# A change to a kernel

A Trainium2 kernel in Tile for eight cores. Each change is traced through the code before it is run; then its result is given, and at the end why.

## The inputs

From the reference program:

~~~python
kernel_name = 'mk_xattn_ffn_d1_seqx_r8_1b8aec'
~~~

The reference program's inputs, by name, type and shape, before any split over the cores:

~~~text
x: bfloat16 [8, 128, 512]
ctx_4096: bfloat16 [8, 128, 512]
mask_1x1xSxS2_ff0: bfloat16 [1, 1, 128, 128]
L0_xattn_q_proj_w: bfloat16 [4096, 512]
L0_xattn_k_proj_w: bfloat16 [1024, 512]
L0_xattn_v_proj_w: bfloat16 [1024, 512]
L0_xattn_o_proj_w: bfloat16 [512, 4096]
L0_xattn_q_norm_w: bfloat16 [128]
L0_xattn_k_norm_w: bfloat16 [128]
L0_ffn_w1: bfloat16 [1376, 512]
L0_ffn_w2: bfloat16 [1376, 512]
L0_ffn_w3: bfloat16 [512, 1376]
~~~

## The kernel

This version passes the check below. Lines that stand in the diff are not repeated here, as marked.

~~~python
import numpy as np
from concourse import mybir, bass
from concourse.masks import make_identity
BF = mybir.dt.bfloat16
F32 = mybir.dt.float32
I16 = mybir.dt.int16
A = mybir.AluOpType
AF = mybir.ActivationFunctionType
AX = mybir.AxisListType
CODE = [-1.0, -0.6961928009986877, -0.5250730514526367, -0.39491748809814453, -0.28444138169288635,
        -0.18477343022823334, -0.09105003625154495, 0.0, 0.07958029955625534, 0.16093020141124725,
        0.24611230194568634, 0.33791524171829224, 0.44070982933044434, 0.5626170039176941,
        0.7229568362236023, 1.0]
QS = 31377.8125
def _bf16(v):
# ... lines 16 to 33 stand in the diff
        "L0_xattn_o_proj_w": (None, ALL),
        "L0_ffn_w1": (ALL, None),
        "L0_ffn_w2": (ALL, None),
        "L0_ffn_w3": (ALL, None),
    }
def kernel(tc, ins, outs):
    nc = tc.nc
    out = outs[0]
    x_d, ctx_d = ins["x"], ins["ctx_4096"]
    mask_d = ins["mask_1x1xSxS2_ff0"]
    wq_d, wk_d = ins["L0_xattn_q_proj_w"], ins["L0_xattn_k_proj_w"]
    wv_d, wo_d = ins["L0_xattn_v_proj_w"], ins["L0_xattn_o_proj_w"]
    w1_d, w2_d, w3_d = ins["L0_ffn_w1"], ins["L0_ffn_w2"], ins["L0_ffn_w3"]
# ... lines 47 to 189 stand in the diff
        for j in range(11):
            cols = 128 if j < 10 else 96
            nc.tensor.transpose(t[0:cols, j * 64:j * 64 + 64], w3r[:, j * 128:j * 128 + cols], ident[0:64, 0:64])
        tv = t[:, 0:704].rearrange("p (j r q) -> p j q r", j=11, r=2)
        dv = w3T[:].rearrange("p j (q r) -> p j q r", r=2)
# ... lines 195 to 337 stand in the diff
~~~

## The check

Each version is built for the chip and then run in the instruction-level simulator with its race detector on. The run must end, and the outputs must be finite and agree with the reference within bounds. A version can fail by a data race, a semaphore race, a deadlock, NaN or inf, wrong values, a read of memory that it has not written, or a refusal by the build. The simulator fills memory that was never written with NaN and refuses most reads of bytes that still belong to an earlier tile. Tile gives a tile its slot at its first write; tiles of one tag take their slots in the order in which the code first writes them, while other ready work may be reordered; a deadlock over slots is found when the kernel is built. The race detector takes semaphore waits and drains, with what follows from them, as order. Queue order serves between TensorE's matmuls and transposes, except in the row-tile case below; on another engine it does not order a compute instruction's write after an earlier compute instruction's read, whatever the distance. It also counts as data races, when nothing orders them, two engines on one PSUM bank and 32-partition quadrant, reads included; two matmuls from different row tiles of one tiling mode into one bank and quadrant; and two Pool instructions in which different Q7 cores both read or both write the same 16 partitions, the cores being counted from each operand's start partition. A wait on an engine's compute instruction covers its earlier compute instructions. Most reads of SBUF or PSUM bytes last written under another tensor's name are refused, padding included.

## Change 1, to the kernel above

~~~diff
--- before.py
+++ after.py
@@ -16,18 +16,21 @@
     u = np.array([v], np.float32).view(np.uint32)
     u = (u + 0x7FFF + ((u >> 16) & 1)) & 0xFFFF0000
     return float(u.astype(np.uint32).view(np.float32)[0])
-BOUND, STEP = [], []
-_cum = -1.0
-for _i in range(15):
-    BOUND.append(float((np.float32(CODE[_i]) + np.float32(CODE[_i + 1])) * np.float32(0.5)) * QS)
-    _d = _bf16(CODE[_i + 1] - _cum)
-    STEP.append(_d)
-    _cum += _d
+BOUND = [float((np.float32(CODE[_i]) + np.float32(CODE[_i + 1])) * np.float32(0.5)) * QS for _i in range(15)]
+def _levels(ids, codes, base=0.0):
+    cum, steps = 0.0, []
+    for i, c in zip(ids, codes):
+        d = _bf16(c - base - cum)
+        steps.append((i, d))
+        cum = _bf16(cum + d)
+    return steps, cum
+POS_A, _base = _levels(range(7, 11), CODE[8:12])
+POS_B, _ = _levels(range(11, 15), CODE[12:], _base)
+NEG_A, _base = _levels(range(6, 2, -1), CODE[6:2:-1])
+NEG_B, _ = _levels(range(2, -1, -1), CODE[2::-1], _base)
 ALL = ("core_a", "core_b", "hbm")
 def input_shard_spec():
     return {
-        "x": (ALL, None, None),
-        "ctx_4096": (ALL, None, None),
         "L0_xattn_q_proj_w": (ALL, None),
         "L0_xattn_k_proj_w": (ALL, None),
         "L0_xattn_v_proj_w": (ALL, None),
@@ -47,143 +50,120 @@
     G8 = [list(range(8))]
     with tc.sbuf_pool(name="const", bufs=1) as cp, tc.sbuf_pool(name="work", bufs=2) as wp, \
             tc.psum_pool(name="ps", bufs=1) as ps:
-        x_sb = cp.tile([128, 512], BF, name="x_sb")
-        c_sb = cp.tile([128, 512], BF, name="c_sb")
-        nc.sync.dma_start(out=c_sb[:], in_=ctx_d[0])
-        nc.scalar.dma_start(out=x_sb[:], in_=x_d[0])
-        wn = cp.tile([128, 3, 512], BF, name="wn")
-        nc.vector.memset(wn[64:128, 2, :], 0.0)
-        nc.sync.dma_start(out=wn[:, 0, :], in_=w1_d[0:128, :])
-        nc.scalar.dma_start(out=wn[0:44, 1, :], in_=w1_d[128:172, :])
-        nc.scalar.dma_start(out=wn[44:128, 1, :], in_=w2_d[0:84, :])
-        nc.sync.dma_start(out=wn[0:88, 2, :], in_=w2_d[84:172, :])
-        w3n = cp.tile([128, 704], BF, name="w3n")
-        w3f = w3_d.rearrange("(p r) c -> p (r c)", r=2)
-        for j, st in enumerate((0, 704, 1408, 2048)):
-            (nc.sync if j % 2 else nc.scalar).dma_start(out=w3n[32 * j:32 * j + 32, :], in_=w3f[:, st:st + 704])
+        wT_all = cp.tile([128, 2, 8, 688], BF, name="wT_all")
+        w3_all = cp.tile([128, 8, 704], BF, name="w3_all")
+        opart = cp.tile([128, 8, 512], BF, name="opart")
+        fin_all = cp.tile([128, 2, 8, 256], BF, name="fin_all")
         wkv = cp.tile([128, 2, 512], BF, name="wkv")
         nc.sync.dma_start(out=wkv[:, 0, :], in_=wk_d[:, :])
         nc.scalar.dma_start(out=wkv[:, 1, :], in_=wv_d[:, :])
-        wq_sb = cp.tile([128, 4, 512], BF, name="wq_sb")
-        nc.sync.dma_start(out=wq_sb[:], in_=wq_d.rearrange("(a p) f -> p a f", p=128))
+        c_raw = cp.tile([128, 8, 512], BF, name="c_raw", tag="craw")
+        x_raw = cp.tile([128, 8, 512], BF, name="x_raw")
+        def load(eng, dst, src, lo, hi):
+            eng.dma_start(out=dst[:, lo:hi, :], in_=src[lo:hi].rearrange("b t f -> t b f"))
+        wn = cp.tile([128, 2240], BF, name="wn")
+        nc.gpsimd.memset(wn[64:128, 1024:1536], 0.0)
+        w3f = w3_d.rearrange("(p r) c -> p (r c)", r=2)
+        wq_sb = cp.tile([128, 4, 512], BF, name="wq_sb", tag="wqraw")
         wo_sb = cp.tile([128, 4, 512], BF, name="wo_sb")
-        nc.scalar.dma_start(out=wo_sb[:], in_=wo_d.rearrange("(a p) f -> p a f", p=128))
         mask_sb = cp.tile([128, 128], BF, name="mask_sb")
-        nc.sync.dma_start(out=mask_sb[:], in_=mask_d[0, 0])
         nw = cp.tile([128, 2], BF, name="nw")
+        x_own = cp.tile([128, 512], BF, name="x_own")
+        load(nc.sync, c_raw, ctx_d, 0, 2)
+        load(nc.scalar, x_raw, x_d, 0, 2)
+        load(nc.sync, c_raw, ctx_d, 2, 4)
+        nc.sync.dma_start(out=wn[:, 0:512], in_=w1_d[0:128, :])
+        nc.sync.dma_start(out=wn[0:44, 512:1024], in_=w1_d[128:172, :])
+        nc.sync.dma_start(out=wn[44:128, 512:1024], in_=w2_d[0:84, :])
+        nc.sync.dma_start(out=wn[0:88, 1024:1536], in_=w2_d[84:172, :])
+        for j, st in enumerate((0, 704, 1408, 2048)):
+            nc.sync.dma_start(out=wn[32 * j:32 * j + 32, 1536:2240], in_=w3f[:, st:st + 704])
         nc.sync.dma_start(out=nw[:, 0:1], in_=ins["L0_xattn_q_norm_w"].rearrange("(p o) -> p o", o=1))
         nc.sync.dma_start(out=nw[:, 1:2], in_=ins["L0_xattn_k_norm_w"].rearrange("(p o) -> p o", o=1))
+        load(nc.sync, x_raw, x_d, 2, 4)
+        nc.sync.dma_start(out=wq_sb[:], in_=wq_d.rearrange("(a p) f -> p a f", p=128))
+        nc.sync.dma_start(out=mask_sb[:], in_=mask_d[0, 0])
+        load(nc.sync, c_raw, ctx_d, 4, 8)
+        load(nc.sync, x_raw, x_d, 4, 8)
+        nc.sync.dma_start(out=wo_sb[:], in_=wo_d.rearrange("(a p) f -> p a f", p=128))
+        pid = nc.sync.partition_id()
+        nc.sync.dma_start(out=x_own[:].unsqueeze(1), in_=x_d[bass.ds(pid, 1)].rearrange("b t f -> t b f"))
         ident = cp.tile([128, 128], BF, name="ident")
         make_identity(nc, ident[:])
         ones = cp.tile([128, 1], BF, name="ones")
         nc.vector.memset(ones[:], 1.0)
         mhalf = cp.tile([128, 1], F32, name="mhalf")
         nc.vector.memset(mhalf[:], -0.5)
-        wqk = cp.tile([128, 1], F32, name="wqk")
-        nc.vector.scalar_tensor_tensor(wqk[:], nw[:, 0:1], float(np.sqrt(128.0)), nw[:, 1:2], A.mult, A.mult)
         nc.scalar.preload_act_table_set("natural_log_exp_and_others")
-        def tp_tile():
-            return ps.tile([128, 1024], BF, name="tp", tag="tp", bufs=2)
-        def mm_tile(name="mm"):
-            return ps.tile([128, 512], F32, name=name, tag="mm", bufs=6)
-        def rstd_of(mv, name):
-            r = wp.tile([128, 1], F32, name=name)
-            nc.vector.tensor_scalar(r[:], mv[:, 1:2], 1e-5, None, A.add)
-            nc.gpsimd.tensor_tensor(r[:], r[:], mhalf[:], A.pow)
-            return r
-        def transpose4(src, dst):
-            t = tp_tile()
-            for k in range(4):
-                nc.tensor.transpose(t[:, k * 128:(k + 1) * 128], src[:, k * 128:(k + 1) * 128], ident[:])
-            nc.vector.tensor_copy(dst, t[:, 0:512])
-        cT = cp.tile([128, 512], BF, name="cT")
-        transpose4(c_sb, cT[:])
-        cT_all = cp.tile([128, 8, 4, 128], BF, name="cT_all")
-        cT_flat = cT_all[:].rearrange("p r k t -> p r (k t)")
-        with tc.collective(replica_groups=G8, shared_outs=[cT_flat], sems=1) as cc:
-            cc.remote_dma_broadcast_einops(cT_flat, cT[:], remote_sem=cc.sems[0], repeat="R p f -> S p R f")
-            cc.wait_inc(cc.sems[0], 16, acquire=[cT_flat])
-        st = wp.tile([128, 6], F32, name="st")
-        nc.vector.bn_stats(st[:], x_sb[:])
-        mv = wp.tile([128, 2], F32, name="mv")
-        nc.vector.bn_aggr(mv[:], st[:])
-        rstd = rstd_of(mv, "rstd")
-        xn = cp.tile([128, 512], BF, name="xn")
-        nc.vector.tensor_scalar(xn[:], x_sb[:], mv[:, 0:1], rstd[:], A.subtract, A.mult)
-        xT = cp.tile([128, 512], BF, name="xT")
-        transpose4(xn, xT[:])
-        xT_all = cp.tile([128, 8, 4, 128], BF, name="xT_all")
-        xT_flat = xT_all[:].rearrange("p r k t -> p r (k t)")
-        with tc.collective(replica_groups=G8, shared_outs=[xT_flat], sems=1) as cc:
-            cc.remote_dma_broadcast_einops(xT_flat, xT[:], remote_sem=cc.sems[0], repeat="R p f -> S p R f")
-            cc.wait_inc(cc.sems[0], 16, acquire=[xT_flat])
-        wkvT = cp.tile([128, 4, 2, 128], BF, name="wkvT")
-        t = tp_tile()
-        for k in range(4):
-            for s in range(2):
-                nc.tensor.transpose(t[:, (k * 2 + s) * 128:(k * 2 + s + 1) * 128], wkv[:, s, k * 128:(k + 1) * 128], ident[:])
-        nc.scalar.copy(wkvT[:].rearrange("p k s d -> p (k s d)"), t[:])
-        wqT = cp.tile([128, 4, 512], BF, name="wqT")
-        for kk in range(2):
-            t = tp_tile()
-            for k in range(2):
-                for a in range(4):
-                    nc.tensor.transpose(t[:, (k * 4 + a) * 128:(k * 4 + a + 1) * 128],
-                                        wq_sb[:, a, (kk * 2 + k) * 128:(kk * 2 + k + 1) * 128], ident[:])
-            nc.scalar.copy(wqT[:, 2 * kk:2 * kk + 2, :].rearrange("p k f -> p (k f)"), t[:])
-        woT = cp.tile([128, 4, 512], BF, name="woT")
-        for hh in range(2):
-            t = tp_tile()
-            for h in range(2):
-                for oc in range(4):
-                    nc.tensor.transpose(t[:, (h * 4 + oc) * 128:(h * 4 + oc + 1) * 128],
-                                        wo_sb[:, oc, (hh * 2 + h) * 128:(hh * 2 + h + 1) * 128], ident[:])
-            nc.scalar.copy(woT[:, 2 * hh:2 * hh + 2, :].rearrange("p k f -> p (k f)"), t[:])
-        def nf4(src, nblk, segs, dst, tag):
-            n = nblk * 64
-            s3 = src.rearrange("p (b c) -> p b c", c=64)
-            am = cp.tile([128, nblk], F32, name="am" + tag)
-            nc.vector.tensor_reduce(am[:], s3, axis=AX.X, op=A.max, apply_absolute_value=True)
-            ri = cp.tile([128, nblk], F32, name="ri" + tag)
-            nc.vector.tensor_scalar(ri[:], am[:], 1e-30, 1.0 / QS, A.max, A.mult)
-            nc.vector.reciprocal(ri[:], ri[:])
-            q = cp.tile([128, nblk, 64], I16, name="q" + tag)
-            nc.vector.tensor_tensor(q[:], s3, ri[:].unsqueeze(2).to_broadcast([128, nblk, 64]), A.mult)
-            acc = [mm_tile("acc" + tag) for _ in segs]
-            for i in range(15):
-                ind = wp.tile([128, n], BF, name="ind" + tag, bufs=4)
-                nc.vector.tensor_scalar(ind[:], q[:].rearrange("p b c -> p (b c)"), BOUND[i], STEP[i], A.is_gt, A.mult)
-                for (a, b), ac in zip(segs, acc):
-                    nc.tensor.matmul(ac[:, 0:b - a], ident[:], ind[:, a:b], start=i == 0, stop=i == 14)
-            for (a, b), ac in zip(segs, acc):
-                nb = (b - a) // 64
-                nc.vector.scalar_tensor_tensor(
-                    dst[:, a:b].rearrange("p (b c) -> p b c", c=64), ac[:, 0:b - a].rearrange("p (b c) -> p b c", c=64), -1.0,
-                    am[:, a // 64:b // 64].unsqueeze(2).to_broadcast([128, nb, 64]), A.add, A.mult)
-        dq12 = cp.tile([128, 1536], BF, name="dq12")
-        nf4(wn[:].rearrange("p t f -> p (t f)"), 24, ((0, 512), (512, 1024), (1024, 1536)), dq12, "a")
-        wT_own = cp.tile([128, 344, 4], BF, name="wT_own")
+        cc_block = tc.collective(replica_groups=G8, shared_outs=[wT_all[:], w3_all[:], opart[:], fin_all[:]], sems=5)
+        with cc_block as cc:
+            _body(nc, tc, cp, wp, ps, cc, locals())
+def _body(nc, tc, cp, wp, ps, cc, env):
+    (out, wT_all, w3_all, opart, fin_all, wkv, c_raw, x_raw, wn, wq_sb, wo_sb, mask_sb, nw, x_own, ident, ones, mhalf) = (
+        env[k] for k in ("out", "wT_all", "w3_all", "opart", "fin_all", "wkv", "c_raw", "x_raw", "wn", "wq_sb", "wo_sb",
+                         "mask_sb", "nw", "x_own", "ident", "ones", "mhalf"))
+    EPS = 128 * 1e-5
+    SUM1 = 128 * 1e-5
+    def tp_tile():
+        return ps.tile([128, 1024], BF, name="tp", tag="tp", bufs=2)
+    def mm_tile(tag):
+        return ps.tile([128, 512], F32, name=tag, tag=tag, bufs=2)
+    wT_own = cp.tile([128, 344, 4], BF, name="wT_own", tag="wqraw")
+    N, NB = 2240, 35
+    def nf4_steps():
+        w3d = wn[:].rearrange("p (b c) -> p b c", c=64)
+        am = cp.tile([128, NB], F32, name="am")
+        nc.vector.tensor_reduce(am[:], w3d, axis=AX.X, op=A.max, apply_absolute_value=True)
+        ri = cp.tile([128, NB], F32, name="ri")
+        nc.vector.tensor_scalar(ri[:], am[:], 1e-30, 1.0 / QS, A.max, A.mult)
+        nc.vector.reciprocal(ri[:], ri[:])
+        q = cp.tile([128, NB, 64], I16, name="q")
+        nc.gpsimd.tensor_tensor(q[:], w3d, ri[:].unsqueeze(2).to_broadcast([128, NB, 64]), A.mult)
+        qf = q[:].rearrange("p b c -> p (b c)")
+        yield
+        accs = {}
+        lists = [("pa", A.is_gt, POS_A), ("pb", A.is_gt, POS_B), ("na", A.is_le, NEG_A), ("nb", A.is_le, NEG_B)]
+        for lv in range(4):
+            for nm, op, steps in lists:
+                if lv >= len(steps):
+                    continue
+                i, d = steps[lv]
+                t = wp.tile([128, N], BF, name="acc_" + nm if lv == 0 else "ind", bufs=1 if lv == 0 else 3)
+                nc.vector.tensor_scalar(t[:], qf, BOUND[i], d, op, A.mult)
+                if lv == 0:
+                    accs[nm] = t
+                else:
+                    nc.gpsimd.dma_start(accs[nm][:], t[:], accum_op=A.add, max_dma_last_dim=2240)
+                    if lv == len(steps) - 1 and nm in ("pb", "nb"):
+                        nc.gpsimd.dma_start(accs["pa" if nm == "pb" else "na"][:], accs[nm][:], accum_op=A.add, max_dma_last_dim=2240)
+                yield
+        dq = cp.tile([128, 2240 + 1376], BF, name="dq", tag="craw")
+        nc.vector.tensor_tensor(accs["pa"][:], accs["pa"][:], accs["na"][:], A.add)
+        yield
+        for lo, hi in ((24, 35), (0, 24)):
+            nc.vector.tensor_tensor(dq[:, lo * 64:hi * 64].rearrange("p (b c) -> p b c", c=64),
+                                    accs["pa"][:, lo * 64:hi * 64].rearrange("p (b c) -> p b c", c=64),
+                                    am[:, lo:hi].unsqueeze(2).to_broadcast([128, hi - lo, 64]), A.mult)
+            yield
+        w3r = dq[0:64, 2240:3616]
+        d3 = dq[:, 1536:2240]
+        nc.sync.dma_start(out=w3r[0:32, 0:704], in_=d3[0:32, :])
+        nc.sync.dma_start(out=w3r[0:32, 704:1376], in_=d3[32:64, 0:672])
+        nc.sync.dma_start(out=w3r[32:64, 0:32], in_=d3[32:64, 672:704])
+        nc.sync.dma_start(out=w3r[32:64, 32:736], in_=d3[64:96, :])
+        nc.sync.dma_start(out=w3r[32:64, 736:1376], in_=d3[96:128, 64:704])
         for tt in range(3):
             rows = 128 if tt < 2 else 88
             t = tp_tile()
             for k in range(4):
-                nc.tensor.transpose(t[:, k * 128:k * 128 + rows], dq12[0:rows, tt * 512 + k * 128:tt * 512 + (k + 1) * 128],
+                nc.tensor.transpose(t[:, k * 128:k * 128 + rows], dq[0:rows, tt * 512 + k * 128:tt * 512 + (k + 1) * 128],
                                     ident[0:rows, 0:rows])
             nc.vector.tensor_copy(wT_own[:, tt * 128:tt * 128 + rows, :].rearrange("p r k -> p k r"),
                                   t[:, 0:512].rearrange("p (k r) -> p k r", k=4)[:, :, 0:rows])
-        wT_all = cp.tile([128, 2, 8, 688], BF, name="wT_all")
-        wo_v = wT_own[:].rearrange("p (g c) k -> p g (c k)", g=2)
-        with tc.collective(replica_groups=G8, shared_outs=[wT_all[:]], sems=1) as cc:
-            cc.remote_dma_broadcast_einops(wT_all[:], wo_v, remote_sem=cc.sems[0], repeat="R p g c -> S p g R c")
-            cc.wait_inc(cc.sems[0], 16, acquire=[wT_all[:]])
-        dq3 = cp.tile([128, 704], BF, name="dq3")
-        nf4(w3n[:], 11, ((0, 384), (384, 704)), dq3, "b")
-        w3r = cp.tile([64, 1376], BF, name="w3r")
-        nc.sync.dma_start(out=w3r[0:32, 0:704], in_=dq3[0:32, :])
-        nc.scalar.dma_start(out=w3r[0:32, 704:1376], in_=dq3[32:64, 0:672])
-        nc.sync.dma_start(out=w3r[32:64, 0:32], in_=dq3[32:64, 672:704])
-        nc.scalar.dma_start(out=w3r[32:64, 32:736], in_=dq3[64:96, :])
-        nc.sync.dma_start(out=w3r[32:64, 736:1376], in_=dq3[96:128, 64:704])
+            yield
+        cc.remote_dma_broadcast_einops(wT_all[:], wT_own[:].rearrange("p (g c) k -> p g (c k)", g=2),
+                                       remote_sem=cc.sems[0], repeat="R p g c -> S p g R c")
+        cc.wait_inc(cc.sems[0], 16, acquire=[wT_all[:]])
         w3T = cp.tile([128, 11, 64], BF, name="w3T")
         nc.gpsimd.memset(w3T[:, 10, :], 0.0)
         t = tp_tile()
@@ -195,143 +175,244 @@
         for r in range(2):
             nc.vector.tensor_copy(dv[:, 0:10, :, r], tv[:, 0:10, :, r])
             nc.vector.tensor_copy(dv[0:96, 10, :, r], tv[0:96, 10, :, r])
-        w3_all = cp.tile([128, 8, 704], BF, name="w3_all")
-        w3T_f = w3T[:].rearrange("p j d -> p (j d)")
-        with tc.collective(replica_groups=G8, shared_outs=[w3_all[:]], sems=1) as cc:
-            cc.remote_dma_broadcast_einops(w3_all[:], w3T_f, remote_sem=cc.sems[0], repeat="R p f -> S p R f")
-            cc.wait_inc(cc.sems[0], 16, acquire=[w3_all[:]])
-        EPS = 128 * 1e-5
-        v_all = cp.tile([128, 8, 128], BF, name="v_all")
-        kT_all = cp.tile([128, 8, 128], BF, name="kT_all")
-        kn = cp.tile([128, 8, 128], BF, name="kn")
-        ssk = cp.tile([128, 8], F32, name="ssk")
-        rk = cp.tile([128, 8], F32, name="rk")
-        junk = cp.tile([128, 128], BF, name="junk")
-        for half in range(2):
-            kvp = []
-            for pr in range(2):
-                t = mm_tile("kv")
-                kvp.append(t)
-                for i in range(2):
-                    b = half * 4 + pr * 2 + i
-                    for k in range(4):
-                        nc.tensor.matmul(t[:, i * 256:(i + 1) * 256], cT_all[:, b, k, :],
-                                         wkvT[:, k, :, :].rearrange("p s d -> p (s d)"), start=k == 0, stop=k == 3)
-                    nc.scalar.activation(junk[:], t[:, i * 256:i * 256 + 128], AF.Square, accum_out=ssk[:, b:b + 1])
-                nc.vector.tensor_copy(v_all[:, half * 4 + pr * 2:half * 4 + pr * 2 + 2, :],
-                                      t[:].rearrange("p (b s d) -> p b s d", b=2, s=2)[:, :, 1, :])
-            hs = slice(half * 4, half * 4 + 4)
-            nc.vector.tensor_scalar(rk[:, hs], ssk[:, hs], EPS, None, A.add)
-            nc.scalar.activation(rk[:, hs], rk[:, hs], AF.Ln)
-            nc.scalar.activation(rk[:, hs], rk[:, hs], AF.Exp, scale=-0.5)
+        yield
+        cc.remote_dma_broadcast_einops(w3_all[:], w3T[:].rearrange("p j d -> p (j d)"), remote_sem=cc.sems[1],
+                                       repeat="R p f -> S p R f")
+        cc.wait_inc(cc.sems[1], 16, acquire=[w3_all[:]])
+    nf4 = nf4_steps()
+    def fill(n=1):
+        for _ in range(n):
+            next(nf4, None)
+    wkvT = cp.tile([128, 4, 2, 128], BF, name="wkvT")
+    t = tp_tile()
+    for k in range(4):
+        for s in range(2):
+            nc.tensor.transpose(t[:, (k * 2 + s) * 128:(k * 2 + s + 1) * 128], wkv[:, s, k * 128:(k + 1) * 128], ident[:])
+    nc.scalar.copy(wkvT[:].rearrange("p k s d -> p (k s d)"), t[:])
+    wqT = cp.tile([128, 4, 512], BF, name="wqT")
+    def wq_transposed():
+        for kk in range(2):
+            t = tp_tile()
+            for k in range(2):
+                for a in range(4):
+                    nc.tensor.transpose(t[:, (k * 4 + a) * 128:(k * 4 + a + 1) * 128],
+                                        wq_sb[:, a, (kk * 2 + k) * 128:(kk * 2 + k + 1) * 128], ident[:])
+            nc.scalar.copy(wqT[:, 2 * kk:2 * kk + 2, :].rearrange("p k f -> p (k f)"), t[:])
+    woT = cp.tile([128, 4, 512], BF, name="woT")
+    def wo_transposed():
+        for hh in range(2):
+            t = tp_tile()
+            for h in range(2):
+                for oc in range(4):
+                    nc.tensor.transpose(t[:, (h * 4 + oc) * 128:(h * 4 + oc + 1) * 128],
+                                        wo_sb[:, oc, (hh * 2 + h) * 128:(hh * 2 + h + 1) * 128], ident[:])
+            nc.scalar.copy(woT[:, 2 * hh:2 * hh + 2, :].rearrange("p k f -> p (k f)"), t[:])
+    wqk = cp.tile([128, 1], F32, name="wqk")
+    nc.vector.scalar_tensor_tensor(wqk[:], nw[:, 0:1], float(np.sqrt(128.0)), nw[:, 1:2], A.mult, A.mult)
+    v_all = cp.tile([128, 8, 128], BF, name="v_all")
+    kT_all = cp.tile([128, 8, 128], BF, name="kT_all")
+    kn = cp.tile([128, 8, 128], BF, name="kn")
+    ssk = cp.tile([128, 8], F32, name="ssk")
+    rk = cp.tile([128, 8], F32, name="rk")
+    junk = cp.tile([128, 128], BF, name="junk")
+    def kv_half(half):
+        cT = cp.tile([128, 4, 4, 128], BF, name="cT", tag="cT", bufs=2)
+        kvp = []
+        for pr in range(2):
+            t = tp_tile()
+            for i in range(2):
+                for k in range(4):
+                    nc.tensor.transpose(t[:, (i * 4 + k) * 128:(i * 4 + k + 1) * 128],
+                                        c_raw[:, half * 4 + pr * 2 + i, k * 128:(k + 1) * 128], ident[:])
+            nc.scalar.copy(cT[:, pr * 2:pr * 2 + 2, :, :].rearrange("p b k t -> p (b k t)"), t[:])
+        for pr in range(2):
+            t = mm_tile("qp")
+            kvp.append(t)
+            for i in range(2):
+                b = half * 4 + pr * 2 + i
+                for k in range(4):
+                    nc.tensor.matmul(t[:, i * 256:(i + 1) * 256], cT[:, pr * 2 + i, k, :],
+                                     wkvT[:, k, :, :].rearrange("p s d -> p (s d)"), start=k == 0, stop=k == 3)
+                nc.scalar.activation(junk[:], t[:, i * 256:i * 256 + 128], AF.Square, accum_out=ssk[:, b:b + 1])
+            nc.vector.tensor_copy(v_all[:, half * 4 + pr * 2:half * 4 + pr * 2 + 2, :],
+                                  t[:].rearrange("p (b s d) -> p b s d", b=2, s=2)[:, :, 1, :])
+        hs = slice(half * 4, half * 4 + 4)
+        nc.vector.tensor_scalar(rk[:, hs], ssk[:, hs], EPS, None, A.add)
+        nc.scalar.activation(rk[:, hs], rk[:, hs], AF.Ln)
+        nc.scalar.activation(rk[:, hs], rk[:, hs], AF.Exp, scale=-0.5)
+        for i in range(4):
+            b = half * 4 + i
+            nc.vector.tensor_scalar(kn[:, b, :], kvp[i // 2][:, (i % 2) * 256:(i % 2) * 256 + 128], rk[:, b:b + 1], None, A.mult)
+        t = tp_tile()
+        for i in range(4):
+            nc.tensor.transpose(t[:, i * 128:(i + 1) * 128], kn[:, half * 4 + i, :], ident[:])
+        nc.vector.tensor_scalar(kT_all[:, hs, :].rearrange("p b t -> p (b t)"), t[:, 0:512], wqk[:], None, A.mult)
+    mv_all = cp.tile([128, 8, 2], F32, name="mv_all")
+    epsq = cp.tile([128, 8], F32, name="epsq")
+    xTs = {}
+    def x_half(half):
+        xT = cp.tile([128, 4, 4, 128], BF, name="xT", tag="xT", bufs=2)
+        xTs[half] = xT
+        for pr in range(2):
+            t = tp_tile()
+            for i in range(2):
+                b = half * 4 + pr * 2 + i
+                st = wp.tile([128, 6], F32, name="st")
+                nc.vector.bn_stats(st[:], x_raw[:, b, :])
+                nc.vector.bn_aggr(mv_all[:, b, :], st[:])
+                xn = wp.tile([128, 512], BF, name="xn")
+                nc.vector.tensor_scalar(xn[:], x_raw[:, b, :], mv_all[:, b, 0:1], None, A.subtract)
+                for k in range(4):
+                    nc.tensor.transpose(t[:, (i * 4 + k) * 128:(i * 4 + k + 1) * 128], xn[:, k * 128:(k + 1) * 128], ident[:])
+            nc.vector.tensor_copy(xT[:, :, pr * 2:pr * 2 + 2, :].rearrange("p k b t -> p b k t"),
+                                  t[:].rearrange("p (b k t) -> p b k t", b=2, k=4))
+        hs = slice(half * 4, half * 4 + 4)
+        nc.vector.tensor_scalar(epsq[:, hs], mv_all[:, hs, 1], 1e-5, EPS, A.add, A.mult)
+    qT = cp.tile([128, 4, 8, 128], BF, name="qT")
+    g_all = cp.tile([128, 8, 4], F32, name="g_all")
+    gi_all = cp.tile([128, 8, 4], F32, name="gi_all")
+    lnq = cp.tile([128, 8, 4], F32, name="lnq")
+    def q_half(half):
+        hs = slice(half * 4, half * 4 + 4)
+        xT = xTs[half]
+        ssp = ps.tile([128, 512], F32, name="ssp", tag="tp", bufs=2)
+        for h in range(4):
+            t = mm_tile("qp")
+            for k in range(4):
+                nc.tensor.matmul(t[:], wqT[:, k, h * 128:(h + 1) * 128], xT[:, k, :, :].rearrange("p b t -> p (b t)"),
+                                 start=k == 0, stop=k == 3)
+            nc.scalar.copy(qT[:, h, hs, :].rearrange("p b t -> p (b t)"), t[:])
+            sq = wp.tile([128, 4, 128], BF, name="sq", bufs=4)
+            nc.gpsimd.tensor_tensor(sq[:], qT[:, h, hs, :], qT[:, h, hs, :], A.mult)
             for i in range(4):
-                b = half * 4 + i
-                nc.vector.tensor_scalar(kn[:, b, :], kvp[i // 2][:, (i % 2) * 256:(i % 2) * 256 + 128], rk[:, b:b + 1], None, A.mult)
-            t = tp_tile()
-            for i in range(4):
-                nc.tensor.transpose(t[:, i * 128:(i + 1) * 128], kn[:, half * 4 + i, :], ident[:])
-            nc.vector.tensor_scalar(kT_all[:, hs, :].rearrange("p b t -> p (b t)"), t[:, 0:512], wqk[:], None, A.mult)
-        qT = cp.tile([128, 4, 8, 128], BF, name="qT")
-        g_all = cp.tile([128, 8, 4], F32, name="g_all")
-        gi_all = cp.tile([128, 8, 4], F32, name="gi_all")
-        lnq = cp.tile([128, 8, 4], F32, name="lnq")
-        for half in range(2):
-            hs = slice(half * 4, half * 4 + 4)
-            ssp = ps.tile([128, 512], F32, name="ssp", tag="mm", bufs=6)
-            for h in range(4):
-                t = mm_tile("qp")
-                for k in range(4):
-                    nc.tensor.matmul(t[:], wqT[:, k, h * 128:(h + 1) * 128], xT_all[:, hs, k, :], start=k == 0, stop=k == 3)
-                nc.scalar.copy(qT[:, h, hs, :].rearrange("p b t -> p (b t)"), t[:])
-                sq = wp.tile([128, 4, 128], BF, name="sq")
-                nc.vector.tensor_tensor(sq[:], qT[:, h, hs, :], qT[:, h, hs, :], A.mult)
-                for i in range(4):
-                    nc.tensor.matmul(ssp[:, i * 4 + h:i * 4 + h + 1], sq[:, i, :], ones[:], start=True, stop=True)
-            nc.vector.tensor_scalar(lnq[:, hs, :].rearrange("p b h -> p (b h)"), ssp[:, 0:16], EPS, None, A.add)
-            nc.scalar.activation(lnq[:, hs, :], lnq[:, hs, :], AF.Ln)
-            nc.scalar.activation(g_all[:, hs, :], lnq[:, hs, :], AF.Exp, scale=-0.5)
-            nc.scalar.activation(gi_all[:, hs, :], lnq[:, hs, :], AF.Exp, scale=0.5)
-        ob = cp.tile([128, 8, 512], BF, name="ob")
-        for b in range(8):
-            mg = wp.tile([128, 4, 128], BF, name="mg")
-            nc.gpsimd.tensor_tensor(mg[:], mask_sb[:].unsqueeze(1).to_broadcast([128, 4, 128]),
-                                    gi_all[:, b, :].unsqueeze(2).to_broadcast([128, 4, 128]), A.mult)
-            s = mm_tile("s")
-            nc.tensor.matmul(s[:], ident[:], mg[:].rearrange("p h t -> p (h t)"), start=True, stop=False)
-            for h in range(4):
-                nc.tensor.matmul(s[:, h * 128:(h + 1) * 128], qT[:, h, b, :], kT_all[:, b, :], start=False, stop=h == 3)
-            mx = wp.tile([128, 4], F32, name="mx")
-            nc.vector.tensor_reduce(mx[:], s[:].rearrange("p (h t) -> p h t", h=4), axis=AX.X, op=A.max)
-            nb = wp.tile([128, 4], F32, name="nb")
-            nc.vector.scalar_tensor_tensor(nb[:], mx[:], -1.0, g_all[:, b, :], A.mult, A.mult)
-            p = wp.tile([128, 4, 128], BF, name="p")
-            sm = wp.tile([128, 4], F32, name="sm")
-            for h in range(4):
-                nc.scalar.activation(p[:, h, :], s[:, h * 128:(h + 1) * 128], AF.Exp, bias=nb[:, h:h + 1],
-                                     scale=g_all[:, b, h:h + 1], accum_out=sm[:, h:h + 1])
-            rs = wp.tile([128, 4], F32, name="rs")
-            nc.vector.reciprocal(rs[:], sm[:])
-            pn = wp.tile([128, 4, 128], BF, name="pn")
-            for h in range(4):
-                nc.vector.tensor_scalar(pn[:, h, :], p[:, h, :], rs[:, h:h + 1], None, A.mult)
-            t = tp_tile()
-            for h in range(4):
-                nc.tensor.transpose(t[:, h * 128:(h + 1) * 128], pn[:, h, :], ident[:])
-            pT = wp.tile([128, 512], BF, name="pT")
-            nc.vector.tensor_copy(pT[:], t[:, 0:512])
-            av = mm_tile("av")
-            nc.tensor.matmul(av[:], v_all[:, b, :], pT[:], start=True, stop=True)
-            aT = wp.tile([128, 4, 128], BF, name="aT")
-            nc.scalar.copy(aT[:].rearrange("p h t -> p (h t)"), av[:])
-            o = mm_tile("o")
-            for h in range(4):
-                nc.tensor.matmul(o[:], aT[:, h, :], woT[:, h, :], start=h == 0, stop=h == 3)
-            nc.scalar.copy(ob[:, b, :], o[:])
-        opart = cp.tile([128, 8, 512], BF, name="opart")
-        with tc.collective(replica_groups=G8, shared_outs=[opart[:]], sems=1) as cc:
-            cc.remote_dma_broadcast_einops(opart[:], ob[:], remote_sem=cc.sems[0], rearrange="R P S F -> S P R F")
-            cc.wait_inc(cc.sems[0], 16, acquire=[opart[:]])
-        acc = ps.tile([128, 512], F32, name="acc", tag="mm", bufs=6)
-        nc.tensor.matmul(acc[:], ident[:], x_sb[:], start=True, stop=False)
-        for r in range(8):
-            nc.tensor.matmul(acc[:], ident[:], opart[:, r, :], start=False, stop=r == 7)
-        x1 = cp.tile([128, 512], F32, name="x1")
-        nc.scalar.copy(x1[:], acc[:])
-        st2 = wp.tile([128, 6], F32, name="st2")
-        nc.vector.bn_stats(st2[:], acc[:])
-        mv2 = wp.tile([128, 2], F32, name="mv2")
-        nc.vector.bn_aggr(mv2[:], st2[:])
-        rstd2 = rstd_of(mv2, "rstd2")
-        yn = cp.tile([128, 512], BF, name="yn")
-        nc.vector.tensor_scalar(yn[:], acc[:], mv2[:, 0:1], rstd2[:], A.subtract, A.mult)
-        yT = cp.tile([128, 512], BF, name="yT")
-        transpose4(yn, yT[:])
-        wTv = wT_all[:].rearrange("p g r (c k) -> p g (r c) k", k=4)
-        hT = cp.tile([128, 11, 128], BF, name="hT")
-        for c0 in (0, 4, 8):
-            n = min(4, 11 - c0)
-            gp, up = mm_tile("gp"), mm_tile("up")
-            for gi, tgt in ((0, gp), (1, up)):
-                for j in range(n):
-                    m = 128 if c0 + j < 10 else 96
-                    for k in range(4):
-                        nc.tensor.matmul(tgt[0:m, j * 128:(j + 1) * 128],
-                                         wTv[:, gi, (c0 + j) * 128:(c0 + j) * 128 + m, k],
-                                         yT[:, k * 128:(k + 1) * 128], start=k == 0, stop=k == 3)
-            sl = wp.tile([128, 512], F32, name="sl")
-            for (pm, j0, j1) in (((128, 0, 4),) if n == 4 else ((128, 0, 2), (96, 2, 3))):
-                nc.scalar.activation(sl[0:pm, j0 * 128:j1 * 128], gp[0:pm, j0 * 128:j1 * 128], AF.Silu)
-                nc.vector.tensor_tensor(hT[0:pm, c0 + j0:c0 + j1, :].rearrange("p j t -> p (j t)"),
-                                        sl[0:pm, j0 * 128:j1 * 128], up[0:pm, j0 * 128:j1 * 128], A.mult)
-        w3v = w3_all[:].rearrange("p r (j d) -> p r j d", j=11)
-        dn = mm_tile("dn")
-        for j in range(11):
+                nc.tensor.matmul(ssp[:, i * 4 + h:i * 4 + h + 1], sq[:, i, :], ones[:], start=True, stop=True)
+        nc.vector.tensor_tensor(lnq[:, hs, :], ssp[:, 0:16].rearrange("p (b h) -> p b h", h=4),
+                                epsq[:, hs].unsqueeze(2).to_broadcast([128, 4, 4]), A.add)
+        nc.scalar.activation(lnq[:, hs, :], lnq[:, hs, :], AF.Ln)
+        nc.scalar.activation(g_all[:, hs, :], lnq[:, hs, :], AF.Exp, scale=-0.5)
+        nc.scalar.activation(gi_all[:, hs, :], lnq[:, hs, :], AF.Exp, scale=0.5)
+    ob = cp.tile([128, 8, 512], BF, name="ob")
+    state = {}
+    def stage_a(b):
+        mg = wp.tile([128, 4, 128], BF, name="mg", bufs=3)
+        nc.gpsimd.tensor_tensor(mg[:], mask_sb[:].unsqueeze(1).to_broadcast([128, 4, 128]),
+                                gi_all[:, b, :].unsqueeze(2).to_broadcast([128, 4, 128]), A.mult)
+        s = mm_tile("s")
+        nc.tensor.matmul(s[:], ident[:], mg[:].rearrange("p h t -> p (h t)"), start=True, stop=False)
+        for h in range(4):
+            nc.tensor.matmul(s[:, h * 128:(h + 1) * 128], qT[:, h, b, :], kT_all[:, b, :], start=False, stop=h == 3)
+        mx = wp.tile([128, 4], F32, name="mx", bufs=3)
+        nc.vector.tensor_reduce(mx[:], s[:].rearrange("p (h t) -> p h t", h=4), axis=AX.X, op=A.max)
+        nb = wp.tile([128, 4], F32, name="nb", bufs=3)
+        nc.vector.scalar_tensor_tensor(nb[:], mx[:], -1.0, g_all[:, b, :], A.mult, A.mult)
+        p = wp.tile([128, 4, 128], BF, name="p", bufs=3)
+        sm = wp.tile([128, 4], F32, name="sm", bufs=3)
+        for h in range(4):
+            nc.scalar.activation(p[:, h, :], s[:, h * 128:(h + 1) * 128], AF.Exp, bias=nb[:, h:h + 1],
+                                 scale=g_all[:, b, h:h + 1], accum_out=sm[:, h:h + 1])
+        rs = wp.tile([128, 4], F32, name="rs", bufs=3)
+        nc.vector.reciprocal(rs[:], sm[:])
+        pn = wp.tile([128, 4, 128], BF, name="pn", bufs=3)
+        for h in range(4):
+            nc.vector.tensor_scalar(pn[:, h, :], p[:, h, :], rs[:, h:h + 1], None, A.mult)
+        state[b] = pn
+    def stage_b(b):
+        pn = state[b]
+        t = tp_tile()
+        for h in range(4):
+            nc.tensor.transpose(t[:, h * 128:(h + 1) * 128], pn[:, h, :], ident[:])
+        pT = wp.tile([128, 512], BF, name="pT", bufs=3)
+        nc.vector.tensor_copy(pT[:], t[:, 0:512])
+        av = mm_tile("ao")
+        nc.tensor.matmul(av[:], v_all[:, b, :], pT[:], start=True, stop=True)
+        aT = wp.tile([128, 4, 128], BF, name="aT", bufs=3)
+        nc.scalar.copy(aT[:].rearrange("p h t -> p (h t)"), av[:])
+        state[b] = aT
+    def stage_c(b):
+        aT = state[b]
+        o = mm_tile("ao")
+        for h in range(4):
+            nc.tensor.matmul(o[:], aT[:, h, :], woT[:, h, :], start=h == 0, stop=h == 3)
+        nc.vector.tensor_copy(ob[:, b, :], o[:])
+    kv_half(0)
+    x_half(0)
+    fill(1)
+    wq_transposed()
+    q_half(0)
+    fill(2)
+    kv_half(1)
+    fill(2)
+    x_half(1)
+    wo_transposed()
+    stage_a(0)
+    fill(2)
+    stage_a(1)
+    stage_b(0)
+    fill(1)
+    q_half(1)
+    for i in range(2, 8):
+        stage_a(i)
+        stage_b(i - 1)
+        stage_c(i - 2)
+        fill(3)
+    stage_b(7)
+    stage_c(6)
+    stage_c(7)
+    nc.scalar.preload_act_table_set("silu_and_others")
+    fill(99)
+    cc.remote_dma_broadcast_einops(opart[:], ob[:], remote_sem=cc.sems[2], rearrange="R P S F -> S P R F")
+    cc.wait_inc(cc.sems[2], 16, acquire=[opart[:]])
+    acc = mm_tile("ao")
+    nc.tensor.matmul(acc[:], ident[:], x_own[:], start=True, stop=False)
+    for r in range(8):
+        nc.tensor.matmul(acc[:], ident[:], opart[:, r, :], start=False, stop=r == 7)
+    x1 = cp.tile([128, 512], F32, name="x1", tag="xT", bufs=2)
+    nc.scalar.copy(x1[:], acc[:])
+    st2 = wp.tile([128, 6], F32, name="st2")
+    nc.vector.bn_stats(st2[:], acc[:])
+    mv2 = wp.tile([128, 2], F32, name="mv2")
+    nc.vector.bn_aggr(mv2[:], st2[:])
+    rstd2 = wp.tile([128, 1], F32, name="rstd2")
+    nc.vector.tensor_scalar(rstd2[:], mv2[:, 1:2], 1e-5, None, A.add)
+    nc.gpsimd.tensor_tensor(rstd2[:], rstd2[:], mhalf[:], A.pow)
+    yn = wp.tile([128, 512], BF, name="yn", tag="xn")
+    nc.vector.tensor_scalar(yn[:], acc[:], mv2[:, 0:1], rstd2[:], A.subtract, A.mult)
+    yT = wp.tile([128, 512], BF, name="yT", tag="xn")
+    t = tp_tile()
+    for k in range(4):
+        nc.tensor.transpose(t[:, k * 128:(k + 1) * 128], yn[:, k * 128:(k + 1) * 128], ident[:])
+    nc.vector.tensor_copy(yT[:], t[:, 0:512])
+    wTv = wT_all[:].rearrange("p g r (c k) -> p g (r c) k", k=4)
+    w3v = w3_all[:].rearrange("p r (j d) -> p r j d", j=11)
+    hT = cp.tile([128, 11, 128], BF, name="hT", tag="xT", bufs=2)
+    dn = mm_tile("ao")
+    fin = wp.tile([128, 2, 256], BF, name="fin", bufs=1)
+    def down(j0, j1):
+        for j in range(j0, j1):
             m = 128 if j < 10 else 96
             nc.tensor.matmul(dn[:], hT[0:m, j, :], w3v[0:m, :, j, :], start=j == 0, stop=j == 10)
-        fin = cp.tile([128, 512], BF, name="fin")
-        nc.vector.tensor_tensor(fin[:], dn[:], x1[:], A.add)
-        fin_all = cp.tile([128, 8, 512], BF, name="fin_all")
-        with tc.collective(replica_groups=G8, shared_outs=[fin_all[:]], sems=1) as cc:
-            cc.remote_dma_broadcast_einops(fin_all[:], fin[:], remote_sem=cc.sems[0], repeat="R p f -> S p R f")
-            cc.wait_inc(cc.sems[0], 16, acquire=[fin_all[:]])
-        nc.sync.dma_start(out=out.rearrange("r p f -> p r f"), in_=fin_all[:])
+    for c0 in (0, 4, 8):
+        n = min(4, 11 - c0)
+        gp, up = mm_tile("s"), mm_tile("qp")
+        for gi, tgt in ((0, gp), (1, up)):
+            for j in range(n):
+                m = 128 if c0 + j < 10 else 96
+                for k in range(4):
+                    nc.tensor.matmul(tgt[0:m, j * 128:(j + 1) * 128],
+                                     wTv[:, gi, (c0 + j) * 128:(c0 + j) * 128 + m, k],
+                                     yT[:, k * 128:(k + 1) * 128], start=k == 0, stop=k == 3)
+        sl = cp.tile([128, 512], F32, name="sl", tag="cT", bufs=2)
+        for (pm, j0, j1) in (((128, 0, 4),) if n == 4 else ((128, 0, 2), (96, 2, 3))):
+            nc.scalar.activation(sl[0:pm, j0 * 128:j1 * 128], gp[0:pm, j0 * 128:j1 * 128], AF.Silu)
+            nc.vector.tensor_tensor(hT[0:pm, c0 + j0:c0 + j1, :].rearrange("p j t -> p (j t)"),
+                                    sl[0:pm, j0 * 128:j1 * 128], up[0:pm, j0 * 128:j1 * 128], A.mult)
+        if c0:
+            down(c0 - 4, c0)
+    down(8, 11)
+    for hf in range(2):
+        nc.vector.tensor_tensor(fin[:, hf, :], dn[:, hf * 256:(hf + 1) * 256], x1[:, hf * 256:(hf + 1) * 256], A.add)
+        cc.remote_dma_broadcast_einops(fin_all[:, hf, :, :], fin[:, hf, :], remote_sem=cc.sems[3 + hf], repeat="R p f -> S p R f")
+    for hf in range(2):
+        cc.wait_inc(cc.sems[3 + hf], 16, acquire=[fin_all[:, hf, :, :]])
+        (nc.sync if hf else nc.scalar).dma_start(out=out[:, :, hf * 256:(hf + 1) * 256].rearrange("r p f -> p r f"),
+                                                 in_=fin_all[:, hf, :, :])
~~~

### Trace

1. Inventory, in diff order.
 - Constants: `STEP` becomes four level lists. `x` and `ctx_4096` leave the shard spec, so every core gets them whole.
 - Set-up: one `wn` [128,2240]. Its zeroing moves from `nc.vector.memset` to `nc.gpsimd.memset(wn[64:128, 1024:1536], 0.0)`. New `c_raw`, `x_raw` and `x_own`; one collective with five semaphores replaces five collectives with one each.
 - NF4: a generator that uses accumulating Pool DMAs. `dq` goes under tag `craw`, `wT_own` under `wqraw`.
 - Attention: halves and stages; PSUM tags `tp`, `qp`, `s`, `ao`, two slots each.
 - FFN: `x1` and `hT` under `xT`, `sl` under `cT`, `yn` and `yT` under `xn`, and `fin_all` in two halves.

2. Levels. `POS_A` takes ids 7..10 with codes 8..11, and `POS_B` ids 11..14 with codes 12..15. `NEG_A` takes ids 6..3 with codes 6..3, and `NEG_B` ids 2..0 with codes 2..0. Crossing bound i upward selects code i+1; `is_le` on bound i selects code i. `_levels` subtracts `base` for the second list. Could the merge of `nb` come too early? `nb` has three entries, so it merges into `na` at lv 2, and `na` gets its fourth entry at lv 3. The sum contains the same terms, and only one bf16 rounding changes place. The values stay near the codes, within about 2^-9.

3. Accumulating DMAs. `nc.gpsimd.dma_start(accs[nm][:], t[:], accum_op=A.add, max_dma_last_dim=2240)` runs on the engine that may accumulate. The Trainium skill's DMA page warns that two accumulates into the same bytes need a completion wait. Each rewrites the tile `accs[nm]`, a tracked write after write, so each waits for the one before. The same page gives a CCE maximum of 2048 elements, and a row here has 2240. Whether the builder splits or accepts this does not show in the printed lines; it stays a small risk.

4. PSUM. Four tags of two slots make eight banks of 2 KiB; `tp` [128,1024] bf16 and `ssp` [128,512] F32 each fill one. `kv_half` holds two `qp` tiles, which equals the slots. `q_half` holds `ssp` in `tp` and calls no `tp_tile` before `ssp` is read. In `ao`, the order is av0, av1, o0, av2, o1 and so on to av7, o6, o7, acc, dn; each is copied out before a third is needed. `acc` is read by `x1`, `bn_stats` and `yn`, all ahead of `dn`'s last use. `dn` accumulates alone in its bank while `gp` and `up` use others. No slot cycle appears.

5. Shared SBUF tags. The fills run 1, 2, 2, 2, 1, then 3 per loop trip. The first makes `q`; the next seven cover levels 1..7; trips i=2 and i=3 cover six more, and i=4 covers the last two and the final add. `dq` is made there, after `kv_half(1)` has read `c_raw`. `wT_own` follows `wq_transposed`. `x1` takes the slot of the first `xT`, `hT` that of the second, both long read. `w3r` is fully written: rows 0:32 by 704+672 columns, rows 32:64 by 32+704+640.

6. Space. The constant tiles come to about 139 KB, the seven 4480-byte NF4 work tiles to 31 KB, other work tiles to about 23 KB: near 193,000 bytes of roughly 212,900. It fits.

7. Query scale. `xn` now only subtracts the mean. With r the reciprocal deviation, the old factor (r²·ss + EPS)^-1/2 times r equals (ss + EPS·(var+1e-5))^-1/2, and `epsq` is `(var + 1e-5)*EPS`. `gi_all` is its inverse, so the mask term cancels. The layouts of `xT` [k,b,t] and `cT` [b,k,t] agree with their matmuls.

8. Collective. Each semaphore serves one broadcast and one wait for 16; the two `fin` halves use `sems[3]` and `sems[4]`. The destinations `wT_all`, `w3_all`, `opart` and `fin_all` have private tags, so an early remote write meets no local use. How the builder treats compute inside the collective block is not printed.

9. The moved memset. Which Pool instructions stand near it? Every other printed Pool compute operand starts at partition 0. Counted from the start partition, the memset gives partitions 64..79 to core 0, up to 112..127 to core 3. An instruction on 128 partitions gives 64..79 to core 4 and 112..127 to core 7. The check counts different cores writing the same 16 partitions as a race, without asking for equal bytes.

10. Does something order them? The later `q` multiply waits for the DMA into `wn[0:88, 1024:1536]`, which waits for the memset, so that pair is closed. `make_identity(nc, ident[:])` is nearer. The DMAs and `partition_id` between them are on the sync and scalar queues, and the `ones` and `mhalf` memsets are on Vector. Its body is not printed; `ident` has 128 partitions. If its first fill is a Pool write, it shares no bytes with `wn`, so no data dependency gives it a wait. The Trainium skill's GPSIMD page says consecutive Pool instructions are no barrier between the Q7 cores; a core begins the next as soon as its own share ends. Core 4 has no share of the memset, so without a wait it may write 64..79 of `ident` while core 0 writes 64..79 of `wn`. Before the change the zeroing was on Vector and the pair did not exist.

11. Remaining places. `x_own` reads row `pid` of the full `x`, matching the token block that `opart` receives. Pool touches no PSUM: `sq`, `mg`, `q` and `rstd2` are all SBUF. `tensor_tensor` on `lnq` has one PSUM input. These raise nothing.

12. Weighing. Arithmetic, slots and space close. The open point is the Pool memset starting at partition 64 beside the identity build, which conflicts if that helper opens on Pool and no wait orders the two. The 2240-element accumulate ranks lower. The forecast is a data race on Pool, with a pass the main alternative if the helper fills on another engine.

Verdict before the run: it fails with a data race (chance of passing: 42 in 100).

### Result

The version passed the check.

## Why change 1 passed

A near version was refused by the build:

~~~text
AssertionError: dma_start(accum_op=add): each DMA descriptor would accumulate 2240 source elements, over the DGE compute engine's limit of 2048 (NEURON_ISA_TPB_DMA_MAX_CCE_ELEMENT); on TRN2 such a descriptor aborts, hangs or returns wrong sums. Pass max_dma_last_dim=4096 (bytes) or smaller to split the rows.
~~~

From that version to this one:

~~~diff
--- before.py
+++ after.py
@@ -134,7 +134,7 @@
                     accs[nm] = t
                 else:
-                    nc.gpsimd.dma_start(accs[nm][:], t[:], accum_op=A.add)
+                    nc.gpsimd.dma_start(accs[nm][:], t[:], accum_op=A.add, max_dma_last_dim=2240)
                     if lv == len(steps) - 1 and nm in ("pb", "nb"):
-                        nc.gpsimd.dma_start(accs["pa" if nm == "pb" else "na"][:], accs[nm][:], accum_op=A.add)
+                        nc.gpsimd.dma_start(accs["pa" if nm == "pb" else "na"][:], accs[nm][:], accum_op=A.add, max_dma_last_dim=2240)
                 yield
         dq = cp.tile([128, 2240 + 1376], BF, name="dq", tag="craw")
~~~

The place nearest to breaking is the level accumulation. Each `t` is `[128, N]` in BF with `N` = 2240, so one contiguous partition row holds 2240 elements, or 4480 bytes.

The near version issued `nc.gpsimd.dma_start(accs[nm][:], t[:], accum_op=A.add)` unsplit. The build refused it: "each DMA descriptor would accumulate 2240 source elements", over the limit of 2048. The deciding rule comes from the message, and the Trainium skill's DMA page gives the same 2048 maximum for the accumulate unit.

The passing lines add `max_dma_last_dim=2240`, on the level adds and on the merge of `pb` into `pa` and `nb` into `na`. The message gives the argument's unit as bytes. At two bytes an element, 2240 bytes is 1120 elements, so a row becomes two equal pieces, both below 2048. Read as elements, 2240 would leave the row whole and the refusal would stand.

Ordering is a separate matter. Successive adds rewrite the same `accs[nm]`, so Tile makes each wait for the one before. The skill page requires that wait, since nothing holds the bytes between an accumulate's read and its write. Neither version's behaviour on a chip was run.

The trace in hindsight. Step 10 carried the forecast. It made a race of `nc.gpsimd.memset(wn[64:128, 1024:1536], 0.0)` beside `make_identity(nc, ident[:])` while noting that the helper's body is not printed. That condition could support a question but not the leading verdict.

The core count in step 9 is right, and the passing version still has the moved memset. The detector reported no conflict. Whether the helper writes on Pool, or what orders it, is not printed, and the pass settles nothing about a chip.

Step 3 reached the deciding place and stopped short. It set 2240 elements against 2048, then said the split "does not show in the printed lines", although the line it quoted carries `max_dma_last_dim=2240`. The effect of that argument was never worked out. A row of 2240 BF elements is 4480 bytes, so a byte limit of 2240 halves it exactly. That the unit is bytes is stated only in the message.

Step 1 miscounts the collectives. The code before the change opens six with one semaphore each, for `cT_flat`, `xT_flat`, `wT_all`, `w3_all`, `opart` and `fin_all`, not five. The slip does not bear on the result.

To carry over. When a change moves sums into accumulating DMAs, count the elements of each descriptor after any split, with the split argument in its own unit (bytes for `max_dma_last_dim`), and compare that with the 2048-element limit.
